# Layer-0 start-up of batch row 0: PSUM bank assignment, PE instruction order and the waits that follow

A Trainium2 kernel in raw Bass, reviewed for correctness before it was run.

## The reference

~~~python
import numpy as np
import jax
import jax.numpy as jnp
def _softmax(x, axis=-1):
    return jax.nn.softmax(x, axis=axis)
def _gelu(x):
    return jax.nn.gelu(x, approximate=True)
def _silu(x):
    return jax.nn.silu(x)
def _sigmoid(x):
    return jax.nn.sigmoid(x)
def _layernorm(x, axis=-1, eps=1e-05):
    m = jnp.mean(x, axis=axis, keepdims=True)
    v = jnp.var(x, axis=axis, keepdims=True)
    return (x - m) / jnp.sqrt(v + eps)
def _scatter_add(tgt, idx, src, axis=0):
    return tgt.at[idx].add(src)
def _segment_sum(src, seg, n):
    return jax.ops.segment_sum(src, seg, n)
kernel_name = 'mk_cond_resid_d4_seqx_r8_59fc8a'
def setup_inputs(seed: int=0):
    np.random.seed(seed)
    _w = jnp.asarray
    def _rec_inputs():
        import jax
        import jax.numpy as jnp
        _rk = jax.random.key(seed)
        x = -0.0002071 + 1 * jax.random.normal(jax.random.fold_in(_rk, 1), (2, 512, 128), jnp.float32)
        _lenS = 512 - jax.random.randint(jax.random.fold_in(_rk, 7), (2,), 0, max(1, 512 // 4) + 1, jnp.int32)
        _lenS2 = 512 - jax.random.randint(jax.random.fold_in(_rk, 8), (2,), 0, max(1, 512 // 4) + 1, jnp.int32)
        cond_8 = jax.random.uniform(jax.random.fold_in(_rk, 11), (2, 8), jnp.float32, 0.0, 0.983423)
        return (x, cond_8)
    x, cond_8 = _rec_inputs()
    def _L0_cond_setup():
        import jax, jax.numpy as jnp
        import numpy as np
        R = 16
        ALPHA = 32.0
        SCALING = ALPHA / R
        key = jax.random.key(seed)
        ks = jax.random.split(key, 6)
        B, T, C, O, E = (16, 1500, 128, 128, 8)
        x = jax.random.normal(ks[0], (B, T, C), dtype=jnp.float32)
        w = jax.random.uniform(ks[1], (B, E), dtype=jnp.float32)
        W_base = jax.random.normal(ks[2], (O, C), dtype=jnp.float32) * 0.02
        b_base = jax.random.normal(ks[3], (O,), dtype=jnp.float32) * 0.02
        As = jax.random.normal(ks[4], (E, R, C), dtype=jnp.float32) * 0.02
        Bs = jax.random.normal(ks[5], (E, O, R), dtype=jnp.float32) * 0.02
        return {'x': x, 'w': w, 'W_base': W_base, 'b_base': b_base, 'As': As, 'Bs': Bs}
    _L0_cond_all = _L0_cond_setup()
    _L0_cond_in = {k: v for k, v in _L0_cond_all.items() if k in ('W_base', 'b_base', 'As', 'Bs')}
    del _L0_cond_all
    def _L1_cond_setup():
        import jax, jax.numpy as jnp
        import numpy as np
        TOP_K = 2
        NUM_MOE_LAYERS = 12
        def _gemma_mlp(x, gate_w, up_w, down_w):
            g = jnp.einsum('bsh,hi->bsi', x, gate_w)
            u = jnp.einsum('bsh,hi->bsi', x, up_w)
            return jnp.einsum('bsi,ih->bsh', jax.nn.gelu(g, approximate=True) * u, down_w)
        key = jax.random.key(seed)
        ks = jax.random.split(key, 8)
        B, S, H, I, E = (32, 32, 128, 512, 8)
        std = 0.02
        return {'x': jax.random.normal(ks[0], (B, S, H), jnp.float32), 'router_logits': jax.random.normal(ks[1], (B, E), jnp.float32), 'skill_gate': jax.random.normal(ks[2], (E, H, I), jnp.float32) * std, 'skill_up': jax.random.normal(ks[3], (E, H, I), jnp.float32) * std, 'skill_down': jax.random.normal(ks[4], (E, I, H), jnp.float32) * std, 'shared_gate': jax.random.normal(ks[5], (H, I), jnp.float32) * std, 'shared_up': jax.random.normal(ks[6], (H, I), jnp.float32) * std, 'shared_down': jax.random.normal(ks[7], (I, H), jnp.float32) * std}
    _L1_cond_all = _L1_cond_setup()
    _L1_cond_in = {k: v for k, v in _L1_cond_all.items() if k in ('skill_gate', 'skill_up', 'skill_down', 'shared_gate', 'shared_up', 'shared_down')}
    del _L1_cond_all
    def _L2_cond_setup():
        import jax, jax.numpy as jnp
        import numpy as np
        key = jax.random.key(seed)
        k1, k2, k3, k4, k5 = jax.random.split(key, 5)
        B, N, T, O, G = (32, 32, 128, 128, 8)
        x = jax.random.normal(k1, (B, N, T), dtype=jnp.float32)
        y = jax.random.uniform(k2, (B, G), dtype=jnp.float32)
        weight = jax.random.normal(k3, (G, O, T), dtype=jnp.float32) * (1.0 / np.sqrt(T))
        mask = jax.random.uniform(k4, (O, T), dtype=jnp.float32)
        bias = jax.random.normal(k5, (O,), dtype=jnp.float32)
        return {'x': x, 'y': y, 'weight': weight, 'mask': mask, 'bias': bias}
    _L2_cond_all = _L2_cond_setup()
    _L2_cond_in = {k: v for k, v in _L2_cond_all.items() if k in ('weight', 'mask', 'bias')}
    del _L2_cond_all
    def _L3_cond_setup():
        import jax, jax.numpy as jnp
        import numpy as np
        key = jax.random.key(seed)
        k1, k2, k3, k4, k5 = jax.random.split(key, 5)
        B, N, T, O, G = (32, 32, 128, 128, 8)
        x = jax.random.normal(k1, (B, N, T), dtype=jnp.float32)
        y = jax.random.uniform(k2, (B, G), dtype=jnp.float32)
        weight = jax.random.normal(k3, (G, O, T), dtype=jnp.float32) * (1.0 / np.sqrt(T))
        mask = jax.random.uniform(k4, (O, T), dtype=jnp.float32)
        bias = jax.random.normal(k5, (O,), dtype=jnp.float32)
        return {'x': x, 'y': y, 'weight': weight, 'mask': mask, 'bias': bias}
    _L3_cond_all = _L3_cond_setup()
    _L3_cond_in = {k: v for k, v in _L3_cond_all.items() if k in ('weight', 'mask', 'bias')}
    del _L3_cond_all
    return {'x': x, 'cond_8': cond_8, 'L0_cond_W_base': _L0_cond_in['W_base'], 'L0_cond_b_base': _L0_cond_in['b_base'], 'L0_cond_As': _L0_cond_in['As'], 'L0_cond_Bs': _L0_cond_in['Bs'], 'L1_cond_skill_gate': _L1_cond_in['skill_gate'], 'L1_cond_skill_up': _L1_cond_in['skill_up'], 'L1_cond_skill_down': _L1_cond_in['skill_down'], 'L1_cond_shared_gate': _L1_cond_in['shared_gate'], 'L1_cond_shared_up': _L1_cond_in['shared_up'], 'L1_cond_shared_down': _L1_cond_in['shared_down'], 'L2_cond_weight': _L2_cond_in['weight'], 'L2_cond_mask': _L2_cond_in['mask'], 'L2_cond_bias': _L2_cond_in['bias'], 'L3_cond_weight': _L3_cond_in['weight'], 'L3_cond_mask': _L3_cond_in['mask'], 'L3_cond_bias': _L3_cond_in['bias']}
def reference(x, cond_8, L0_cond_W_base, L0_cond_b_base, L0_cond_As, L0_cond_Bs, L1_cond_skill_gate, L1_cond_skill_up, L1_cond_skill_down, L1_cond_shared_gate, L1_cond_shared_up, L1_cond_shared_down, L2_cond_weight, L2_cond_mask, L2_cond_bias, L3_cond_weight, L3_cond_mask, L3_cond_bias):
    import jax
    import jax.numpy as jnp
    def _L0_cond_ref(x, w, W_base, b_base, As, Bs):
        import jax, jax.numpy as jnp
        import numpy as np
        R = 16
        ALPHA = 32.0
        SCALING = ALPHA / R
        out = jnp.einsum('btc,oc->bto', x, W_base) + b_base
        h = jnp.einsum('btc,erc->bter', x, As)
        lora = jnp.einsum('bter,eor,be->bto', h, Bs, w)
        return out + lora * SCALING
    def _L1_cond_ref(x, router_logits, skill_gate, skill_up, skill_down, shared_gate, shared_up, shared_down):
        import jax, jax.numpy as jnp
        import numpy as np
        TOP_K = 2
        NUM_MOE_LAYERS = 12
        def _gemma_mlp(x, gate_w, up_w, down_w):
            g = jnp.einsum('bsh,hi->bsi', x, gate_w)
            u = jnp.einsum('bsh,hi->bsi', x, up_w)
            return jnp.einsum('bsi,ih->bsh', jax.nn.gelu(g, approximate=True) * u, down_w)
        B = x.shape[0]
        E = skill_gate.shape[0]
        rw = jax.nn.softmax(router_logits.astype(jnp.float32), axis=-1)
        w, sel = jax.lax.top_k(rw, TOP_K)
        w = w / w.sum(axis=-1, keepdims=True)
        w = w.astype(x.dtype)
        scale = 1.0 / NUM_MOE_LAYERS
        w = scale * w + (1.0 - scale) * jax.lax.stop_gradient(w)
        dense_w = jnp.zeros((B, E), x.dtype).at[jnp.arange(B)[:, None], sel].add(w)
        def step(acc, params):
            g, u, d, we = params
            return (acc + we[:, None, None] * _gemma_mlp(x, g, u, d), None)
        out, _ = jax.lax.scan(step, jnp.zeros_like(x), (skill_gate, skill_up, skill_down, dense_w.T))
        out = out + _gemma_mlp(x, shared_gate, shared_up, shared_down)
        return out
    def _L2_cond_ref(x, y, weight, mask, bias):
        import jax, jax.numpy as jnp
        import numpy as np
        masked_w = weight * mask[None, :, :]
        w_bot = jnp.einsum('bg,got->bot', y, masked_w)
        return jnp.einsum('bnt,bot->bno', x, w_bot) + bias
    def _L3_cond_ref(x, y, weight, mask, bias):
        import jax, jax.numpy as jnp
        import numpy as np
        masked_w = weight * mask[None, :, :]
        w_bot = jnp.einsum('bg,got->bot', y, masked_w)
        return jnp.einsum('bnt,bot->bno', x, w_bot) + bias
    x = x + _L0_cond_ref(x, cond_8, L0_cond_W_base, L0_cond_b_base, L0_cond_As, L0_cond_Bs)
    x = x + _L1_cond_ref(x, cond_8, L1_cond_skill_gate, L1_cond_skill_up, L1_cond_skill_down, L1_cond_shared_gate, L1_cond_shared_up, L1_cond_shared_down)
    x = x + _L2_cond_ref(x, cond_8, L2_cond_weight, L2_cond_mask, L2_cond_bias)
    x = x + _L3_cond_ref(x, cond_8, L3_cond_weight, L3_cond_mask, L3_cond_bias)
    return x
_drawn_inputs = setup_inputs
def setup_inputs(seed=0):
    import zlib
    import numpy as np
    out = dict(_drawn_inputs(seed))
    spreads = {}
    factors = {'L0_cond_b_base': 3.951,
     'L1_cond_skill_gate': 8.0,
     'L1_cond_skill_up': 8.0,
     'L1_cond_skill_down': 8.0,
     'L1_cond_shared_gate': 6.409,
     'L1_cond_shared_up': 6.284,
     'L1_cond_shared_down': 6.285}
    for name, (base, spread) in spreads.items():
        noise = np.random.default_rng([zlib.crc32(name.encode()), seed]).standard_normal(out[name].shape)
        drawn = base * np.exp(spread * noise) if base else spread * noise
        out[name] = jnp.asarray(drawn.astype(out[name].dtype))
    for name, factor in factors.items():
        out[name] = (out[name] * factor).astype(out[name].dtype)
    return out
~~~

## The kernel before

This version passed the check below.

~~~python
from contextlib import ExitStack
import concourse.bass as bass
from concourse import mybir
ALU = mybir.AluOpType
ACT = mybir.ActivationFunctionType
AX_X = mybir.AxisListType.X
F32 = mybir.dt.float32
F32R = mybir.dt.float32r
BF16 = mybir.dt.bfloat16
U32 = mybir.dt.uint32
P = 128
LORA_SCALING = 32.0 / 16
def cond_resid_kernel(
    nc: bass.Bass,
    x: bass.AP,
    cond: bass.AP,
    w_base: bass.AP,
    b_base: bass.AP,
    lora_a: bass.AP,
    lora_b: bass.AP,
    skill_gate: bass.AP,
    skill_up: bass.AP,
    skill_down: bass.AP,
    shared_gate: bass.AP,
    shared_up: bass.AP,
    shared_down: bass.AP,
    w_l2: bass.AP,
    mask_l2: bass.AP,
    bias_l2: bass.AP,
    w_l3: bass.AP,
    mask_l3: bass.AP,
    bias_l3: bass.AP,
    out: bass.AP,
):
    B, T, D = x.shape
    E = cond.shape[1]
    R = lora_a.shape[1]
    I = skill_gate.shape[2]
    assert D == P and E * R == P and T == 4 * P and B == 2
    NT = T // P
    NC = I // P
    UNITS = [(b, k) for b in range(B) for k in range(3)]
    STEPS = len(UNITS) * NC
    SLOTS = 3
    H_SLOTS = 4
    LAG = 3
    HALF = STEPS // B
    NSETS = 1 + 2 * B
    def weight_set(b, k):
        return 0 if k == 0 else 2 * b + k
    ctx = ExitStack()
    with ctx:
        def sb(name, shape, dt=F32):
            return ctx.enter_context(nc.sbuf_tensor(name, shape, dt))
        def sem(name):
            return ctx.enter_context(nc.semaphore(name))
        ident = sb("ident", [P, P])
        tiny = sb("tiny", [P, 3])
        x_nat = sb("x_nat", [P, B, NT, D])
        xT = sb("xT", [P, T])
        xT_hi = sb("xT_hi", [P, T], F32R)
        xT_lo = sb("xT_lo", [P, T], F32R)
        a_sb = sb("a_sb", [P, D])
        b_nat = sb("b_nat", [P, E, R])
        wbase_sb = sb("wbase_sb", [P, D])
        bT_w = sb("bT_w", [P, B, P])
        w0_eff = sb("w0_eff", [P, B, P])
        w0_hi = sb("w0_hi", [P, P], F32R)
        w0_lo = sb("w0_lo", [P, P], F32R)
        bias0 = sb("bias0", [P, 1])
        cond_col = sb("cond_col", [P, B])
        cond_row = sb("cond_row", [P, B, E])
        own_group = sb("own_group", [P, 1, E])
        cond_own = sb("cond_own", [P, B, E])
        top_val = sb("top_val", [P, B, 8])
        top_idx = sb("top_idx", [P, B, 8], U32)
        top_dif = sb("top_dif", [P, B, 8])
        top_exp = sb("top_exp", [P, B, 8])
        z_sum = sb("z_sum", [P, B, 1])
        z_inv = sb("z_inv", [P, B, 1])
        probs = sb("probs", [P, B, 2])
        pair_sum = sb("pair_sum", [P, B, 1])
        pair_inv = sb("pair_inv", [P, B, 1])
        route_w = sb("route_w", [P, B, 2])
        x1 = sb("x1", [P, B, T])
        x1_hi = sb("x1_hi", [P, B, T], F32R)
        x1_lo = sb("x1_lo", [P, B, T], F32R)
        w_raw = sb("w_raw", [P, NSETS, 3, I])
        w_hi = sb("w_hi", [P, NSETS, 3, I], F32R)
        w_lo = sb("w_lo", [P, NSETS, 3, I], F32R)
        gelu_g = sb("gelu_g", [P, SLOTS, T])
        h = sb("h", [P, H_SLOTS, T])
        h_hi = sb("h_hi", [P, H_SLOTS, T], F32R)
        h_lo = sb("h_lo", [P, H_SLOTS, T], F32R)
        gw = sb("gw", [P, 2, E, P])
        mask_nat = sb("mask_nat", [P, 2, P])
        wsum = sb("wsum", [P, 2, B, P])
        wmask = sb("wmask", [P, 2, B, P])
        wres = sb("wres", [P, 2, B, P])
        a3_bias = sb("a3_bias", [P, 2, B, P])
        a3T, bias23 = a3_bias[:, 0], a3_bias[:, 1]
        w23 = sb("w23", [P, B, P])
        bias2_row = sb("bias2_row", [P, P])
        bias3_col = sb("bias3_col", [P, 1])
        bias2_a3 = sb("bias2_a3", [P, B, P])
        bias2_sum = sb("bias2_sum", [P, B])
        bias23_col = sb("bias23_col", [P, B])
        x2T = sb("x2T", [P, B, T])
        out_sb = sb("out_sb", [P, B, NT, D])
        ones_bf16 = nc.const_aps.tensor(1.0, (P, P), BF16)
        def bank(name):
            return ctx.enter_context(nc.psum_tensor(name, [P, T], F32))
        gate_ps = [bank(f"gate_ps{i}") for i in range(SLOTS)]
        up_ps = [bank(f"up_ps{i}") for i in range(SLOTS)]
        acc_ps = [bank(f"acc_ps{b}") for b in range(B)]
        xT_ps = [[gate_ps[0], up_ps[2]], [acc_ps[1], acc_ps[1]]]
        bT_ps = gate_ps[1]
        busy_ps = gate_ps[2]
        w0_ps = [up_ps[0], up_ps[1]]
        x1_ps = [[acc_ps[0], up_ps[2]], [acc_ps[1]]]
        fold_ps = acc_ps[0]
        out_ps = [[acc_ps[0], gate_ps[1]], [gate_ps[0], up_ps[0]]]
        x_in = [sem(f"x_in{b}") for b in range(B)]
        condrow_in = sem("condrow_in")
        lora_a_in = sem("lora_a_in")
        lora_b_in = sem("lora_b_in")
        wbase_in = sem("wbase_in")
        bias0_in = sem("bias0_in")
        w_in = [[sem(f"w_in{s}_{m}") for m in range(3)] for s in range(NSETS)]
        gw_in = sem("gw_in")
        mask_in = sem("mask_in")
        bias23_in = sem("bias23_in")
        out_done = sem("out_done")
        tiny_ready = sem("tiny_ready")
        ident_ready = sem("ident_ready")
        xT_ps_ready = sem("xT_ps_ready")
        xT_ready = sem("xT_ready")
        bT_ps_ready = sem("bT_ps_ready")
        bT_w_ready = sem("bT_w_ready")
        w0_ps_ready = sem("w0_ps_ready")
        w0_ready = sem("w0_ready")
        xT_hi_ready = sem("xT_hi_ready")
        xT_lo_ready = sem("xT_lo_ready")
        w0_hi_ready = sem("w0_hi_ready")
        w0_lo_ready = sem("w0_lo_ready")
        x1_ps_ready = sem("x1_ps_ready")
        x1_hi_ready = sem("x1_hi_ready")
        x1_ready = sem("x1_ready")
        x1_lo_ready = sem("x1_lo_ready")
        topk_step = sem("topk_step")
        top_exp_ready = sem("top_exp_ready")
        route_step = sem("route_step")
        w_hi_ready = sem("w_hi_ready")
        w_lo_ready = sem("w_lo_ready")
        gate_ready = sem("gate_ready")
        up_ready = sem("up_ready")
        gelu_done = sem("gelu_done")
        h_ready = sem("h_ready")
        h_hi_ready = sem("h_hi_ready")
        h_lo_by_dve = sem("h_lo_by_dve")
        h_lo_by_pool = sem("h_lo_by_pool")
        down_done = sem("down_done")
        select_step = sem("select_step")
        wsum_step = sem("wsum_step")
        wmask_ready = sem("wmask_ready")
        wres_ready = sem("wres_ready")
        bias2_a3_ready = sem("bias2_a3_ready")
        bias_step = sem("bias_step")
        a3_ps_ready = sem("a3_ps_ready")
        a3_ready = sem("a3_ready")
        w23_ps_ready = sem("w23_ps_ready")
        w23_ready = sem("w23_ready")
        x2_ready = sem("x2_ready")
        out_ps_ready = sem("out_ps_ready")
        out_ready = sem("out_ready")
        SPLIT_AT = {3 * n + m: (ws, m) for n, ws in enumerate(range(1, NSETS)) for m in range(3)}
        ROW1_AT = 8
        FOLD_AT = 20
        SUMS_AT = {s: 2 for s in range(3, 13)} | {s: 3 for s in range(13, 17)}
        POOL_LO = (13, 15)
        def h_lo_made(s):
            if s in POOL_LO:
                return h_lo_by_pool, POOL_LO.index(s) + 1
            return h_lo_by_dve, s + 1 - sum(n < s for n in POOL_LO)
        def h_columns(s):
            return [slice(0, T // 2), slice(T // 2, T)] if s == STEPS - 1 else [slice(0, T)]
        def x1_columns(b, half):
            n = T // len(x1_ps[b])
            return slice(half * n, (half + 1) * n)
        TAIL_ORDER = (1, 0)
        BUSY = (24 * P, 4 * P)
        CHAINS = 2 * B
        block = ctx.enter_context(nc.Block())
        @block.sync
        def _(sp):
            x_v = x.rearrange("b (p n) d -> b p n d", n=NT)
            sp.dma_start(b_nat[:], lora_b.rearrange("e o r -> o e r")).then_inc(lora_b_in, 16)
            sp.dma_start(x_nat[:, 0], x_v[0]).then_inc(x_in[0], 16)
            sp.dma_start(a_sb[:], lora_a.rearrange("e r c -> (e r) c")).then_inc(lora_a_in, 16)
            sp.dma_start(w_raw[:, 0, 0], shared_gate).then_inc(w_in[0][0], 16)
            sp.dma_start(x_nat[:, 1], x_v[1]).then_inc(x_in[1], 16)
            sp.dma_start(bias0[:], b_base.rearrange("(p a) -> p a", a=1)).then_inc(bias0_in, 16)
            sp.dma_start(w_raw[:, 0, 1], shared_up).then_inc(w_in[0][1], 16)
            sp.dma_start(w_raw[:, 0, 2].rearrange("p (c d) -> p c d", c=NC),
                         shared_down.rearrange("(c p) d -> p c d", p=P)).then_inc(w_in[0][2], 16)
            def fetch_experts(b):
                for k in range(2):
                    e = sp.value_load(top_idx[0:1, b, k:k + 1], min_val=0, max_val=E - 1)
                    s = weight_set(b, k + 1)
                    sp.dma_start(w_raw[:, s, 0], skill_gate[bass.ds(e, 1)].rearrange("a h i -> (a h) i")) \
                        .then_inc(w_in[s][0], 16)
                    sp.dma_start(w_raw[:, s, 1], skill_up[bass.ds(e, 1)].rearrange("a h i -> (a h) i")) \
                        .then_inc(w_in[s][1], 16)
                    sp.dma_start(w_raw[:, s, 2].rearrange("p (c d) -> p c d", c=NC),
                                 skill_down[bass.ds(e, 1)].rearrange("a (c p) d -> p (a c) d", p=P)) \
                        .then_inc(w_in[s][2], 16)
            sp.wait_ge(topk_step, 2 * B + 1)
            fetch_experts(0)
            for layer, (w, m) in enumerate([(w_l2, mask_l2), (w_l3, mask_l3)]):
                sp.dma_start(mask_nat[:, layer], m).then_inc(mask_in, 16)
                sp.dma_start(gw[:, layer], w.rearrange("g o t -> o g t")).then_inc(gw_in, 16)
            sp.dma_start(bias2_row[:], bias_l2.partition_broadcast(P)).then_inc(bias23_in, 16)
            sp.dma_start(bias3_col[:], bias_l3.rearrange("(p a) -> p a", a=1)).then_inc(bias23_in, 16)
            fetch_experts(1)
            out_v = out.rearrange("b (p n) d -> b p n d", n=NT)
            first, second = slice(0, NT // 2), slice(NT // 2, NT)
            sp.wait_ge(out_ready, 1)
            sp.dma_start(out_v[0][:, first], out_sb[:, 0, first]).then_inc(out_done, 16)
            sp.wait_ge(out_ready, 3)
            sp.dma_start(out.rearrange("b (p n) d -> p b n d", n=NT)[:, :, second], out_sb[:, :, second]) \
                .then_inc(out_done, 16)
            sp.wait_ge(out_ready, 4)
            sp.dma_start(out_v[1][:, first], out_sb[:, 1, first]).then_inc(out_done, 16)
            sp.wait_ge(out_done, 3 * 16)
        @block.gpsimd
        def _(pool):
            pool.dma_start(wbase_sb[:], w_base).then_inc(wbase_in, 16)
            nc.gpsimd.memset(tiny[:], 0.0).then_inc(tiny_ready, 1)
            nc.gpsimd.memset(ident[:], 0.0).then_inc(ident_ready, 1)
            pool.wait_ge(ident_ready, 1)
            nc.gpsimd.affine_select(out=ident[:], in_=ident[:], compare_op=ALU.not_equal, fill=1.0, base=0,
                                    pattern=[[-1, P]], channel_multiplier=1).then_inc(ident_ready, 1)
            def split_lo(ws, m):
                pool.wait_ge(w_in[ws][m], 16)
                pool.wait_ge(w_hi_ready, 3 * ws + m + 1)
                nc.gpsimd.tensor_tensor(w_lo[:, ws, m], w_raw[:, ws, m], w_hi[:, ws, m].bitcast(F32),
                                        ALU.subtract).then_inc(w_lo_ready, 1)
            for m in range(3):
                split_lo(0, m)
            pool.wait_ge(w0_ready, 2)
            pool.wait_ge(w0_hi_ready, 1)
            nc.gpsimd.tensor_tensor(w0_lo[:], w0_eff[:, 1], w0_hi[:].bitcast(F32), ALU.subtract) \
                .then_inc(w0_lo_ready, 1)
            for s in range(STEPS):
                if s in SPLIT_AT:
                    split_lo(*SPLIT_AT[s])
                if s in POOL_LO:
                    i = s % H_SLOTS
                    pool.wait_ge(h_ready, s + 1)
                    pool.wait_ge(h_hi_ready, s + 1)
                    pool.wait_ge(down_done, s - H_SLOTS + 1)
                    nc.gpsimd.tensor_tensor(h_lo[:, i], h[:, i], h_hi[:, i].bitcast(F32), ALU.subtract) \
                        .then_inc(h_lo_by_pool, 1)
            pool.wait_ge(wsum_step, CHAINS * E)
            pool.wait_ge(ident_ready, 2)
            pool.wait_ge(mask_in, 32)
            for n, layer in enumerate((1, 0)):
                for b in range(B):
                    nc.gpsimd.tensor_tensor(wmask[:, layer, b], wsum[:, layer, b], mask_nat[:, layer], ALU.mult) \
                        .then_inc(wmask_ready, 1)
                for b in range(B):
                    pool.wait_ge(wmask_ready, B * n + b + 1)
                    nc.gpsimd.tensor_tensor(wres[:, layer, b], wmask[:, layer, b], ident[:], ALU.add) \
                        .then_inc(wres_ready, 1)
                if layer == 1:
                    pool.wait_ge(bias23_in, 32)
                    for b in range(B):
                        pool.wait_ge(wres_ready, b + 1)
                        nc.gpsimd.tensor_tensor(bias2_a3[:, b], wres[:, 1, b], bias2_row[:], ALU.mult) \
                            .then_inc(bias2_a3_ready, 1)
        @block.scalar
        def _(act):
            act.dma_start(cond_row[:].rearrange("p b e -> p (b e)"),
                          cond.rearrange("b e -> (b e)").partition_broadcast(P)).then_inc(condrow_in, 16)
            act.wait_ge(tiny_ready, 1)
            nc.scalar.activation(tiny[:, 1:2], tiny[:, 0:1], ACT.Exp)
            act.wait_ge(topk_step, B + 1)
            nc.scalar.activation(top_exp[:], top_dif[:], ACT.Exp).then_inc(top_exp_ready, 1)
            nc.scalar.activation(tiny[:, 2:3], tiny[:, 0:1], ACT.Gelu_apprx_tanh)
            def w_split(s, m):
                act.wait_ge(w_in[s][m], 16)
                nc.scalar.activation(w_hi[:, s, m], w_raw[:, s, m], ACT.Copy).then_inc(w_hi_ready, 1)
            def x1_upper(b):
                act.wait_ge(bias0_in, 16)
                for half, bank in enumerate(x1_ps[b]):
                    ts = x1_columns(b, half)
                    act.wait_ge(x1_ps_ready, 2 * b + half + 1)
                    nc.scalar.activation(x1_hi[:, b, ts], bank[:, 0:ts.stop - ts.start], ACT.Identity,
                                         bias=bias0[:, 0:1]).then_inc(x1_hi_ready, 1)
            x1_upper(0)
            act.wait_ge(xT_ps_ready, 3)
            nc.scalar.activation(xT_hi[:], xT_ps[1][0][:], ACT.Copy).then_inc(xT_hi_ready, 1)
            act.wait_ge(w_hi_ready, 2)
            w_split(0, 2)
            act.wait_ge(w0_ready, 2)
            nc.scalar.activation(w0_hi[:], w0_eff[:, 1], ACT.Copy).then_inc(w0_hi_ready, 1)
            def h_upper(s):
                if s >= H_SLOTS:
                    act.wait_ge(down_done, s - H_SLOTS + 1)
                for part, ts in enumerate(h_columns(s)):
                    act.wait_ge(h_ready, s + part + 1)
                    nc.scalar.activation(h_hi[:, s % H_SLOTS, ts], h[:, s % H_SLOTS, ts], ACT.Copy) \
                        .then_inc(h_hi_ready, 1)
            for s in range(STEPS + 1):
                if s < STEPS:
                    act.wait_ge(gate_ready, s + 1)
                    if s >= SLOTS:
                        act.wait_ge(h_ready, s - SLOTS + 1)
                    nc.scalar.activation(gelu_g[:, s % SLOTS], gate_ps[s % SLOTS][:], ACT.Gelu_apprx_tanh) \
                        .then_inc(gelu_done, 1)
                if s >= 1:
                    h_upper(s - 1)
                if s in SPLIT_AT:
                    w_split(*SPLIT_AT[s])
                if s == ROW1_AT + 1:
                    x1_upper(1)
                if s == FOLD_AT + 1:
                    act.wait_ge(a3_ps_ready, 1)
                    nc.scalar.activation(a3_bias[:].rearrange("p a b t -> p (a b t)"), fold_ps[:], ACT.Copy) \
                        .then_inc(a3_ready, 1)
        @block.vector
        def _(dve):
            dve.wait_ge(ident_ready, 2)
            nc.vector.reduce_sum(own_group[:], ident[:].rearrange("p (a g o) -> p a g o", a=1, o=R), AX_X) \
                .then_inc(select_step, 1)
            dve.wait_ge(condrow_in, 16)
            dve.wait_ge(select_step, 1)
            nc.vector.tensor_tensor(cond_own[:], cond_row[:], own_group[:].to_broadcast([P, B, E]), ALU.mult) \
                .then_inc(select_step, 1)
            nc.vector.max(top_val[:, 0], cond_row[:, 0]).then_inc(topk_step, 1)
            dve.wait_ge(select_step, 2)
            nc.vector.reduce_sum(cond_col[:], cond_own[:], AX_X).then_inc(select_step, 1)
            nc.vector.max(top_val[:, 1], cond_row[:, 1]).then_inc(topk_step, 1)
            def weight_lora(b):
                nc.vector.tensor_scalar(bT_w[:, b], bT_ps[:, 0:P], cond_col[:, b:b + 1], LORA_SCALING,
                                        ALU.mult, ALU.mult).then_inc(bT_w_ready, 1)
            dve.wait_ge(select_step, 3)
            dve.wait_ge(bT_ps_ready, 1)
            for b in range(B):
                weight_lora(b)
            dve.wait_ge(topk_step, B)
            nc.vector.tensor_tensor(top_dif[:], top_val[:], top_val[:, :, 0:1].to_broadcast([P, B, 8]),
                                    ALU.subtract).then_inc(topk_step, 1)
            for b in range(B):
                nc.vector.max_index(top_idx[:, b], top_val[:, b], cond_row[:, b]).then_inc(topk_step, 1)
            def copy_xT(half):
                ts = slice(half * T // 2, (half + 1) * T // 2)
                dve.wait_ge(xT_ps_ready, half + 1)
                nc.vector.tensor_copy(xT[:, ts], xT_ps[0][half][:, ts]).then_inc(xT_ready, 1)
            def layer0_weight(b):
                dve.wait_ge(w0_ps_ready, b + 1)
                nc.vector.tensor_tensor(w0_eff[:, b], w0_ps[b][:, 0:P], ident[:], ALU.add).then_inc(w0_ready, 1)
            copy_xT(0)
            layer0_weight(0)
            copy_xT(1)
            layer0_weight(1)
            for m in range(2):
                dve.wait_ge(w_in[0][m], 16)
                nc.vector.tensor_copy(w_hi[:, 0, m], w_raw[:, 0, m]).then_inc(w_hi_ready, 1)
            def x1_lower(b):
                for half, bank in enumerate(x1_ps[b]):
                    ts = x1_columns(b, half)
                    dve.wait_ge(x1_hi_ready, 2 * b + half + 1)
                    nc.vector.tensor_scalar(x1[:, b, ts], bank[:, 0:ts.stop - ts.start], bias0[:, 0:1], None,
                                            ALU.add).then_inc(x1_ready, 1)
                dve.wait_ge(x1_ready, 2 + b)
                nc.vector.tensor_tensor(x1_lo[:, b], x1[:, b], x1_hi[:, b].bitcast(F32), ALU.subtract) \
                    .then_inc(x1_lo_ready, 1)
            dve.wait_ge(bias0_in, 16)
            x1_lower(0)
            dve.wait_ge(xT_ps_ready, 3)
            dve.wait_ge(xT_hi_ready, 1)
            nc.vector.tensor_tensor(xT_lo[:], xT_ps[1][0][:], xT_hi[:].bitcast(F32), ALU.subtract) \
                .then_inc(xT_lo_ready, 1)
            def routing_weights():
                done = [0]
                def route(instruction):
                    done[0] += 1
                    instruction.then_inc(route_step, 1)
                    dve.wait_ge(route_step, done[0])
                dve.wait_ge(top_exp_ready, 1)
                route(nc.vector.reduce_sum(z_sum[:], top_exp[:], AX_X))
                route(nc.vector.reciprocal(z_inv[:], z_sum[:]))
                route(nc.vector.tensor_tensor(probs[:], top_exp[:, :, 0:2], z_inv[:].to_broadcast([P, B, 2]), ALU.mult))
                route(nc.vector.reduce_sum(pair_sum[:], probs[:], AX_X))
                route(nc.vector.reciprocal(pair_inv[:], pair_sum[:]))
                route(nc.vector.tensor_tensor(route_w[:], probs[:], pair_inv[:].to_broadcast([P, B, 2]), ALU.mult))
            assert sum(SUMS_AT.values()) == CHAINS * E
            def group_sums(first, count):
                for n in range(first, first + count):
                    g, layer, b = n // CHAINS, n % CHAINS // B, n % B
                    scalar = cond_row[:, b, g:g + 1]
                    dve.wait_ge(gw_in, 32)
                    if g == 0:
                        nc.vector.tensor_scalar(wsum[:, layer, b], gw[:, layer, g], scalar, None, ALU.mult) \
                            .then_inc(wsum_step, 1)
                    else:
                        dve.wait_ge(wsum_step, n - CHAINS + 1)
                        nc.vector.scalar_tensor_tensor(wsum[:, layer, b], gw[:, layer, g], scalar, wsum[:, layer, b],
                                                       ALU.mult, ALU.add).then_inc(wsum_step, 1)
            def h_product(s):
                b, k = UNITS[s // NC]
                i, j = s % SLOTS, s % H_SLOTS
                dve.wait_ge(up_ready, s + 1)
                dve.wait_ge(gelu_done, s + 1)
                if s >= H_SLOTS:
                    dve.wait_ge(h_hi_ready, s - H_SLOTS + 1)
                    dve.wait_ge(*h_lo_made(s - H_SLOTS))
                for ts in h_columns(s):
                    if k == 0:
                        nc.vector.tensor_tensor(h[:, j, ts], up_ps[i][:, ts], gelu_g[:, i, ts], ALU.mult) \
                            .then_inc(h_ready, 1)
                    else:
                        nc.vector.scalar_tensor_tensor(h[:, j, ts], up_ps[i][:, ts], route_w[:, b, k - 1:k],
                                                       gelu_g[:, i, ts], ALU.mult, ALU.mult).then_inc(h_ready, 1)
            def h_lower(s):
                i = s % H_SLOTS
                dve.wait_ge(h_ready, s + len(h_columns(s)))
                dve.wait_ge(h_hi_ready, s + len(h_columns(s)))
                if s >= H_SLOTS:
                    dve.wait_ge(down_done, s - H_SLOTS + 1)
                nc.vector.tensor_tensor(h_lo[:, i], h[:, i], h_hi[:, i].bitcast(F32), ALU.subtract) \
                    .then_inc(h_lo_by_dve, 1)
            def output(b, half):
                m = NT // 2
                dve.wait_ge(out_ps_ready, 2 * b + (half if b == 0 else TAIL_ORDER.index(half)) + 1)
                nc.vector.tensor_tensor(out_sb[:, b, half * m:(half + 1) * m],
                                        out_ps[b][half][:, 0:m * P].rearrange("p (n o) -> p n o", n=m),
                                        bias23[:, b:b + 1].to_broadcast([P, m, P]), ALU.add).then_inc(out_ready, 1)
            for s in range(STEPS + 1):
                if s < STEPS:
                    h_product(s)
                if s >= 1 and s - 1 not in POOL_LO:
                    h_lower(s - 1)
                if s == 2:
                    routing_weights()
                if s == ROW1_AT + 1:
                    x1_lower(1)
                if s in SUMS_AT:
                    group_sums(sum(n for t, n in SUMS_AT.items() if t < s), SUMS_AT[s])
                if s == HALF + 3:
                    dve.wait_ge(down_done, HALF)
                    nc.vector.tensor_tensor(x2T[:, 0], acc_ps[0][:], x1[:, 0], ALU.add).then_inc(x2_ready, 1)
                if s == FOLD_AT - 2:
                    dve.wait_ge(bias2_a3_ready, B)
                    nc.vector.reduce_sum(bias2_sum[:], bias2_a3[:], AX_X).then_inc(bias_step, 1)
                    dve.wait_ge(bias_step, 1)
                    nc.vector.tensor_scalar(bias23_col[:], bias2_sum[:], bias3_col[:, 0:1], None, ALU.add) \
                        .then_inc(bias_step, 1)
                if s == FOLD_AT + 2:
                    dve.wait_ge(w23_ps_ready, 1)
                    nc.vector.tensor_copy(w23[:].rearrange("p b o -> p (b o)"), fold_ps[:, 0:B * P]) \
                        .then_inc(w23_ready, 1)
            dve.wait_ge(a3_ready, 1)
            output(0, 0)
            dve.wait_ge(down_done, STEPS)
            for half in TAIL_ORDER:
                for n in range(half * NT // 2, (half + 1) * NT // 2):
                    ts = slice(n * P, (n + 1) * P)
                    nc.vector.tensor_tensor(x2T[:, 1, ts], acc_ps[1][:, ts], x1[:, 1, ts], ALU.add) \
                        .then_inc(x2_ready, 1)
            output(0, 1)
            for half in TAIL_ORDER:
                output(1, half)
        @block.tensor
        def _(pe):
            mm = nc.tensor.matmul
            def keep_busy(columns):
                for first in range(0, columns, P):
                    n = min(P, columns - first)
                    mm(busy_ps[:, 0:n], ones_bf16, ones_bf16[:, 0:n], start=True, stop=True)
            def transpose_x(b, ns):
                pe.wait_ge(x_in[b], 16)
                for n in ns:
                    last = nc.tensor.transpose(xT_ps[b][2 * n // NT][:, n * P:(n + 1) * P], x_nat[:, b, n], ident[:])
                last.then_inc(xT_ps_ready, 1)
            def layer0_base(b):
                pe.wait_ge(wbase_in, 16)
                mm(w0_ps[b][:, 0:P], wbase_sb[:], ident[:], start=True, stop=False)
            def layer0_lora(b):
                pe.wait_ge(bT_w_ready, b + 1)
                pe.wait_ge(lora_a_in, 16)
                mm(w0_ps[b][:, 0:P], a_sb[:], bT_w[:, b], start=False, stop=True).then_inc(w0_ps_ready, 1)
            def layer0_row0():
                pe.wait_ge(w0_ready, 1)
                for half, bank in enumerate(x1_ps[0]):
                    ts = x1_columns(0, half)
                    pe.wait_ge(xT_ready, half + 1)
                    mm(bank[:, 0:ts.stop - ts.start], w0_eff[:, 0], xT[:, ts], start=True, stop=True) \
                        .then_inc(x1_ps_ready, 1)
            def layer0_row1():
                bank = x1_ps[1][0]
                pe.wait_ge(xT_hi_ready, 1)
                pe.wait_ge(w0_hi_ready, 1)
                pe.wait_ge(w0_lo_ready, 1)
                pe.wait_ge(xT_lo_ready, 1)
                mm(bank[:], w0_hi[:], xT_hi[:], start=True, stop=False)
                mm(bank[:], w0_lo[:], xT_hi[:], start=False, stop=False)
                mm(bank[:], w0_hi[:], xT_lo[:], start=False, stop=True).then_inc(x1_ps_ready, 1)
            keep_busy(BUSY[0])
            pe.wait_ge(ident_ready, 2)
            pe.wait_ge(lora_b_in, 16)
            nc.tensor.transpose(bT_ps[:, 0:P], b_nat[:].rearrange("p e r -> p (e r)"), ident[:]) \
                .then_inc(bT_ps_ready, 1)
            for b in range(B):
                layer0_base(b)
            transpose_x(0, range(0, NT // 2))
            transpose_x(0, range(NT // 2, NT))
            for b in range(B):
                layer0_lora(b)
            keep_busy(BUSY[1])
            layer0_row0()
            transpose_x(1, range(NT))
            def product(s, m, part):
                b, k = UNITS[s // NC]
                ws, c = weight_set(b, k), s % NC
                cols = slice(c * P, (c + 1) * P)
                ps = (gate_ps, up_ps)[m][s % SLOTS]
                if part == 0:
                    if s >= SLOTS:
                        pe.wait_ge((gelu_done, h_ready)[m], s - SLOTS + 1)
                    pe.wait_ge(w_hi_ready, 3 * ws + m + 1)
                    pe.wait_ge(x1_hi_ready, b + 2)
                    mm(ps[:], w_hi[:, ws, m, cols], x1_hi[:, b], start=True, stop=False)
                elif part == 1:
                    pe.wait_ge(w_lo_ready, 3 * ws + m + 1)
                    mm(ps[:], w_lo[:, ws, m, cols], x1_hi[:, b], start=False, stop=False)
                else:
                    pe.wait_ge(x1_lo_ready, b + 1)
                    mm(ps[:], w_hi[:, ws, m, cols], x1_lo[:, b], start=False, stop=True) \
                        .then_inc((gate_ready, up_ready)[m], 1)
            def down_upper(s):
                b, k = UNITS[s // NC]
                ws, c, i = weight_set(b, k), s % NC, s % H_SLOTS
                cols = slice(c * P, (c + 1) * P)
                pe.wait_ge(w_lo_ready, 3 * ws + 3)
                pe.wait_ge(h_hi_ready, s + len(h_columns(s)))
                mm(acc_ps[b][:], w_hi[:, ws, 2, cols], h_hi[:, i], start=s % HALF == 0, stop=False)
                mm(acc_ps[b][:], w_lo[:, ws, 2, cols], h_hi[:, i], start=False, stop=False)
            def down_lower(s):
                b, k = UNITS[s // NC]
                ws, c, i = weight_set(b, k), s % NC, s % H_SLOTS
                cols = slice(c * P, (c + 1) * P)
                pe.wait_ge(*h_lo_made(s))
                mm(acc_ps[b][:], w_hi[:, ws, 2, cols], h_lo[:, i], start=False, stop=s % HALF == HALF - 1) \
                    .then_inc(down_done, 1)
            def output(b, half):
                for j in range(NT // 2):
                    if b == 1:
                        pe.wait_ge(x2_ready, 2 + TAIL_ORDER.index(half) * NT // 2 + j)
                    n = half * NT // 2 + j
                    last = mm(out_ps[b][half][:, j * P:(j + 1) * P], x2T[:, b, n * P:(n + 1) * P], w23[:, b],
                              start=True, stop=True)
                last.then_inc(out_ps_ready, 1)
            pe.wait_ge(w0_ready, B)
            pe.wait_ge(w_hi_ready, 1)
            for half in range(2):
                ts = x1_columns(0, half)
                pe.wait_ge(x1_hi_ready, half + 1)
                for s in range(SLOTS):
                    mm(gate_ps[s][:, ts], w_hi[:, 0, 0, s * P:(s + 1) * P], x1_hi[:, 0, ts],
                       start=half == 0, stop=False)
            for s in range(SLOTS):
                if s == SLOTS - 1:
                    pe.wait_ge(x1_ready, 2)
                product(s, 1, 0)
            for s in range(SLOTS):
                product(s, 0, 1)
            for s in range(SLOTS):
                product(s, 0, 2)
                product(s, 1, 1)
                product(s, 1, 2)
            pe.wait_ge(x1_ready, 1)
            for s in range(SLOTS, STEPS + LAG):
                if s < STEPS:
                    for m in range(2):
                        for part in range(3):
                            product(s, m, part)
                if s == ROW1_AT:
                    layer0_row1()
                if s == FOLD_AT:
                    pe.wait_ge(x2_ready, 1)
                    pe.wait_ge(wres_ready, B)
                    for b in range(B):
                        nc.tensor.transpose(fold_ps[:, b * P:(b + 1) * P], wres[:, 1, b], ident[:])
                    pe.wait_ge(bias_step, 2)
                    for b in range(B):
                        last = nc.tensor.transpose(fold_ps[:, (B + b) * P:(B + b + 1) * P],
                                                   bias23_col[:, b:b + 1].to_broadcast([P, P]), ident[:])
                    last.then_inc(a3_ps_ready, 1)
                if s == FOLD_AT + 2:
                    pe.wait_ge(a3_ready, 1)
                    pe.wait_ge(wres_ready, 2 * B)
                    for b in range(B):
                        last = mm(fold_ps[:, b * P:(b + 1) * P], wres[:, 0, b], a3T[:, b], start=True, stop=True)
                    last.then_inc(w23_ps_ready, 1)
                if s == HALF + LAG:
                    pe.wait_ge(x1_ready, 3)
                down_upper(s - LAG)
                if s == STEPS + LAG - 2:
                    pe.wait_ge(w23_ready, 1)
                    output(0, 0)
                down_lower(s - LAG)
            output(0, 1)
            for half in TAIL_ORDER:
                output(1, half)
_INS = ["x", "cond_8", "L0_cond_W_base", "L0_cond_b_base", "L0_cond_As", "L0_cond_Bs",
        "L1_cond_skill_gate", "L1_cond_skill_up", "L1_cond_skill_down",
        "L1_cond_shared_gate", "L1_cond_shared_up", "L1_cond_shared_down",
        "L2_cond_weight", "L2_cond_mask", "L2_cond_bias", "L3_cond_weight", "L3_cond_mask", "L3_cond_bias"]
def kernel(**inputs):
    import numpy as np
    import concourse.bacc as bacc
    from concourse.bass_utils import run_bass_kernel_spmd
    nc = bacc.Bacc("TRN2", target_bir_lowering=False, num_devices=1)
    arrays, args = {}, []
    for name in _INS:
        a = np.ascontiguousarray(inputs[name])
        arrays[f"in_{name}"] = a
        args.append(nc.dram_tensor(f"in_{name}", a.shape, mybir.dt.from_np(a.dtype), kind="ExternalInput").ap())
    args.append(nc.dram_tensor("out", inputs["x"].shape, F32, kind="ExternalOutput").ap())
    cond_resid_kernel(nc, *args)
    r = run_bass_kernel_spmd(nc, [arrays], core_ids=[0])
    return r.results[0]["out"]
~~~

## The change

The change shortens the start of the kernel, where row 0 goes through layer 0 before the expert steps begin. The LoRA product for row 0 is issued between the two halves of the x transpose, so that `w0_eff[:, 0]` is ready earlier. The first half of row 0's layer-0 result now goes to `up_ps[2]` and the second to `acc_ps[0]`. The up product of step 2 then waits for one evacuated half instead of two, and the wait for the other half moves to just before the down projection first writes `acc_ps[0]`.

~~~diff
--- before.py
+++ after.py
@@ -116,9 +116,9 @@
         xT_ps = [[gate_ps[0], up_ps[2]], [acc_ps[1], acc_ps[1]]]
         bT_ps = gate_ps[1]
         busy_ps = gate_ps[2]
         w0_ps = [up_ps[0], up_ps[1]]
-        x1_ps = [[acc_ps[0], up_ps[2]], [acc_ps[1]]]
+        x1_ps = [[up_ps[2], acc_ps[0]], [acc_ps[1]]]
         fold_ps = acc_ps[0]
         out_ps = [[acc_ps[0], gate_ps[1]], [gate_ps[0], up_ps[0]]]
         x_in = [sem(f"x_in{b}") for b in range(B)]
         condrow_in = sem("condrow_in")
@@ -514,11 +514,11 @@
                 .then_inc(bT_ps_ready, 1)
             for b in range(B):
                 layer0_base(b)
             transpose_x(0, range(0, NT // 2))
+            layer0_lora(0)
             transpose_x(0, range(NT // 2, NT))
-            for b in range(B):
-                layer0_lora(b)
+            layer0_lora(1)
             keep_busy(BUSY[1])
             layer0_row0()
             transpose_x(1, range(NT))
             def product(s, m, part):
@@ -571,17 +571,17 @@
                     mm(gate_ps[s][:, ts], w_hi[:, 0, 0, s * P:(s + 1) * P], x1_hi[:, 0, ts],
                        start=half == 0, stop=False)
             for s in range(SLOTS):
                 if s == SLOTS - 1:
-                    pe.wait_ge(x1_ready, 2)
+                    pe.wait_ge(x1_ready, 1)
                 product(s, 1, 0)
             for s in range(SLOTS):
                 product(s, 0, 1)
             for s in range(SLOTS):
                 product(s, 0, 2)
                 product(s, 1, 1)
                 product(s, 1, 2)
-            pe.wait_ge(x1_ready, 1)
+            pe.wait_ge(x1_ready, 2)
             for s in range(SLOTS, STEPS + LAG):
                 if s < STEPS:
                     for m in range(2):
                         for part in range(3):
~~~

## The check

The check is the build for the chip, then a run in the instruction-level simulator with its race detector on. The run must end, and the outputs must be finite and agree with the reference within bounds. The ways it can end:

A. it passes
B. a data race: two accesses to the same memory (SBUF, PSUM or DRAM) that nothing orders, a PSUM bank conflict among them
C. a semaphore race: a wait that different increments can meet, or an increment or clear that is not ordered with a wait and can change what the wait sees
D. deadlock or hang: instructions wait on each other for ever, whether the build finds the cycle, the simulator stops, or the run times out
E. NaN or inf turns up in an output or on the way
F. wrong values: finite, but they differ from the reference by more than the check allows
G. a read of memory that was never written or still holds another tile's data, or an access out of bounds
H. the build refuses the kernel: no space, an operand or instruction that the hardware rules do not allow, or a check of the builder such as low-precision accumulation
I. the chip stops the program with an error

## The review, before the run

**Bank use at the start.** The swap changes who holds `up_ps[2]` and when, so its life comes first.

`xT_ps = [[gate_ps[0], up_ps[2]], ...]` puts the second half of row 0's transposed x in `up_ps[2]`, columns 256:512. DVE reads it in `copy_xT(1)`, which raises `xT_ready` to 2.

With `x1_ps = [[up_ps[2], acc_ps[0]], ...]`, `layer0_row0` at half 0 writes `up_ps[2][:, 0:256]`. Before that write PE waits for `pe.wait_ge(w0_ready, 1)` and, from `pe.wait_ge(xT_ready, half + 1)`, for `xT_ready` 1.

DVE's order is `copy_xT(0)`, `layer0_weight(0)`, `copy_xT(1)`, `layer0_weight(1)`. `xT_ready` 1 is the end of `copy_xT(0)`, and `w0_ready` 1 is the end of `layer0_weight(0)`. Both come before `copy_xT(1)`, so neither wait covers the DVE read of `up_ps[2]`.

The other PE waits ahead of this matmul do not cover it either. `layer0_lora(1)` waits for `bT_w_ready` 2 and `lora_a_in`. `keep_busy(BUSY[1])` is four small matmuls and carries no semaphore.

So a PE write of columns 0:256 and a DVE read of columns 256:512 of one bank, on all 128 partitions, have no order between them. The bytes are disjoint. The Trainium skill, "PSUM — Partial Sum Buffer", says a TensorE write and a VectorE read on the same bank and quadrant collide even at disjoint columns, and that guarding must be by bank.

Before the change, half 0 went to `acc_ps[0]`, and `up_ps[2]` was written only at half 1, behind `xT_ready` 2. The old list order was what kept the bank safe.

**How close in time.** `copy_xT(1)` moves 256 fp32 columns from PSUM, about (120+256)/0.96 ≈ 390 ns. After the second transposes PE has only `layer0_lora(1)` and four short matmuls to run. The two accesses lie close together, and if DVE is late, `w0_ready` 1 releases both at once. An ordering check needs no actual overlap.

**`acc_ps[0]` at half 1.** The matmul waits for `xT_ready` 2 and the bank has no earlier user. Safe.

**`product(2, 1, 0)` on `up_ps[2]`.** `pe.wait_ge(x1_ready, 1)` means DVE has read half 0. DVE had itself waited for `x1_hi_ready` 1, so ACT's read is finished too. The weaker count fits the new assignment.

**`down_upper(0)` on `acc_ps[0]`.** `pe.wait_ge(x1_ready, 2)` stands before the loop from `SLOTS`, and the first down product is at s = 3. Row 1 later adds one, and `pe.wait_ge(x1_ready, 3)` still matches. Safe.

**ACT against DVE on the x1 banks.** `x1_lower` waits for `x1_hi_ready` per half, so `x1_upper` and `x1_lower` never read one bank together. These two are safe against each other.

**Moved `layer0_lora(0)`.** It needs `bT_w_ready` 1, which DVE produces before `copy_xT(0)`, and a DMA that waits on nothing. No cycle arises. The open group in `up_ps[0]` shares no bank with the transposes. `w0_ps_ready` still counts 1, 2 in row order.

**Other reused banks.** `gate_ps[0]` is rewritten after `xT_ready` 1, `gate_ps[1]` after `bT_w_ready` 2, and `up_ps[0]` and `up_ps[1]` after `w0_ready` 2. Safe.

**Written bits and values.** `start=True` at half 0 clears bits over the bank, not data, so the transposed x would survive and the arithmetic is unchanged. Every x1 column is written before it is read. Shapes, dtypes and DMA are untouched.

**Least trusted place:** the half-0 matmul of `layer0_row0` into `up_ps[2]` against `copy_xT(1)`. A pass would need a detector that compares bytes only, or only accesses that overlap in time.

A 13%, B 82%, C 1%, D 1%, E 0.5%, F 1%, G 0.5%, H 0.5%, I 0.5%.

Forecast: B

## The result

The version failed with a data race.

~~~text
PsumBankConflict: PSUM bank conflict (core 0): PE WRITE(up_ps2) and the earlier DVE READ(up_ps2) both use PSUM bank 5, partitions 0-31, and nothing orders them: the earlier instruction is DVE instruction #13 and engine PE is only synchronized with DVE instructions through #12. Two engines may not access one 2048-byte PSUM bank within the same 32-partition quadrant at the same time, reads included and whether or not their bytes overlap (here partitions 0-127 on DVE and 0-127 on PE): the bank is one single-ported RAM per partition and the hardware does not arbitrate. On trn2 the NEFF runs to completion and NRT reports TRAINIUM_NC_ERROR_TYPE_PSUM_COLLISION (NRT_EXEC_COMPLETED_WITH_ERR, code 1004), a colliding read can return corrupted data and a colliding Activation or DVE write is mostly dropped; measured for every pairing of a PE write, an Activation read or write and a DVE read or write in one block, clean across quadrants and across banks. Order the two with a semaphore wait, or put them on different banks. (neuron-cc's scheduler fences such pairs, in a pass concourse does not run; Tile serializes the accesses to each PSUM bank.)
Prior Instruction I-435 : DVE TensorCopy wait:S[xT_ps_ready]>=2 out=[dt.float32@xT_set+256:[[512, 128], [1, 256]]] in=[dt.float32@up_ps2_set+256:[[512, 128], [1, 256]]]  update:S[xT_ready]++1
Current Instruction I-831 :  PE Matmult wait:S[xT_ready]>=1 out=[dt.float32@up_ps2_set:[[512, 128], [1, 256]]] in=[dt.float32@xT_set:[[512, 128], [1, 256]], dt.float32@w0_eff_set:[[256, 128], [1, 128]]] start_tensor_calc=True stop_tensor_calc=True tile_size=(128, 128) tile_position=(0, 0)  update:S[x1_ps_ready]++1
~~~

## The repair

A later version passed the same check. Against the failing version:

~~~diff
--- before.py
+++ after.py
@@ -113,9 +113,9 @@
         gate_ps = [bank(f"gate_ps{i}") for i in range(SLOTS)]
         up_ps = [bank(f"up_ps{i}") for i in range(SLOTS)]
         acc_ps = [bank(f"acc_ps{b}") for b in range(B)]
-        xT_ps = [[gate_ps[0], up_ps[2]], [acc_ps[1], acc_ps[1]]]
+        xT_ps = [[gate_ps[0], gate_ps[2]], [acc_ps[1], acc_ps[1]]]
         bT_ps = gate_ps[1]
-        busy_ps = gate_ps[2]
+        busy_ps = acc_ps[1]
         w0_ps = [up_ps[0], up_ps[1]]
         x1_ps = [[up_ps[2], acc_ps[0]], [acc_ps[1]]]
         fold_ps = acc_ps[0]
~~~

## Why

The cause is one list, `x1_ps = [[up_ps[2], acc_ps[0]], [acc_ps[1]]]`, read together with a line the change left alone: `xT_ps = [[gate_ps[0], up_ps[2]], [acc_ps[1], acc_ps[1]]]`. The bank `up_ps[2]` holds the second half of row 0's transposed x in columns 256:512. After the change it also receives the first half of row 0's layer-0 result, in columns 0:256.

The reader is `copy_xT(1)` on DVE. The new writer is the half-0 matmul of `layer0_row0` on PE. Its waits are `pe.wait_ge(w0_ready, 1)` and, at half 0, `pe.wait_ge(xT_ready, half + 1)`, which is a wait for 1.

Counting DVE instructions from 1 gives:

- #1 to #5: the group selection and the two `max` calls.
- #6 and #7: `weight_lora`.
- #8: `top_dif`.
- #9 and #10: `max_index`.
- #11: `copy_xT(0)`, which raises `xT_ready` to 1.
- #12: `layer0_weight(0)`, which raises `w0_ready` to 1.
- #13: `copy_xT(1)`, which raises `xT_ready` to 2.

The two waits reach #11 and #12, and #13 stays uncovered. The message says the same: "the earlier instruction is DVE instruction #13 and engine PE is only synchronized with DVE instructions through #12". Its operands match too: the copy reads `up_ps2_set+256` and the matmul writes `up_ps2_set` from column 0.

In the version before, `up_ps[2]` was written at half 1, where the same line waits for `xT_ready` 2, the increment of `copy_xT(1)` itself. Half 0 went to `acc_ps[0]`, which had no earlier user.

In the repair, `xT_ps = [[gate_ps[0], gate_ps[2]], [acc_ps[1], acc_ps[1]]]` removes the fault. The half-0 matmul is now the first use of `up_ps[2]`, so no DVE read of that bank is pending. The new bank is covered: the next gate matmul into `gate_ps[2]` follows, on PE, the half-1 wait for `xT_ready` 2. This is a cure, because the two accesses now touch different banks.

`busy_ps = acc_ps[1]` does not touch the reported pair, but the bank choice needs it. `keep_busy(BUSY[1])` runs after the row-0 transposes, with no wait on `copy_xT(1)`. Left in `gate_ps[2]`, it would write columns 0:128 of the bank that DVE may still be reading, which is the same fault in another place (not run). In `acc_ps[1]` all the busy matmuls precede `transpose_x(1, range(NT))` on PE. The other engines first read that bank behind `xT_ps_ready` 3.

The moved `layer0_lora(0)` and the exchanged `x1_ready` counts have no part in the fault, and the repair keeps both. By program order the move cannot make `w0_ready` 1 come later, and it adds or drops no wait on #13. With the old LoRA order the swapped list would still leave #13 uncovered (not run).

A smaller repair would wait for `xT_ready` 2 before half 0, at the cost of some of the early start (not run). The message reports missing order. It does not show whether the two accesses would overlap in time, or for how long.

## On a chip

It can do harm on a chip: the Trainium skill's page "PSUM — Partial Sum Buffer" reports that a TensorE write overlapping a VectorE read in one bank and quadrant raises a collision error and mostly gives the reader wrong data, even at disjoint columns. Here the damaged data would be the second half of `xT`, which feeds row 0's layer 0. That rests on the skill page and the tool's message; whether these two instructions meet in time on a chip is not run.

## The review in hindsight

The review was right about the cause and the letter. The deciding step was to list DVE's order, `copy_xT(0)`, `layer0_weight(0)`, `copy_xT(1)`, `layer0_weight(1)`, and place the increments on it: "Both come before `copy_xT(1)`, so neither wait covers the DVE read of `up_ps[2]`." The message's #12 and #13 are `layer0_weight(0)` and `copy_xT(1)` in that order.

The second step that mattered was to judge by bank. Columns 0:256 and 256:512 share no byte, and the review did not let that settle the question. It also closed the remaining routes to an order, the waits in `layer0_lora(1)` and the busy matmuls, before it named the pair. The changed `x1_ready` counts, which look riskier, were worked through and correctly found safe.

## What to carry to other kernels

When banks in an assignment list change places, redo the wait of every write for its new bank: a wait chosen per half may have protected the bank that half used to own. For each other engine that touches the bank, number its instructions, find the last one that the writer's waits cover, and check that its last access to the bank's earlier contents is not after it. Judge PSUM by bank and 32-partition quadrant, since disjoint columns do not keep two engines apart. When a repair moves a tenant to another bank, check that bank's filler work as well.
